# A change to a kernel

A Trainium2 kernel in raw Bass. Each change is traced through the code before it is run; then its result is given, and at the end why.

## The inputs

From the reference program:

~~~python
kernel_name = 'mk_xattn_ffn_d2_seqx_r4_86fa63'
~~~

The reference program's inputs, by name, type and shape:

~~~text
x: float32 [2, 1024, 256]
ctx_1024: float32 [2, 77, 256]
mask_Bx1x1xS2_ik0: int32 [2, 1, 1, 77]
L0_xattn_Wq: float32 [256, 256]
L0_xattn_bq: float32 [256]
L0_xattn_Wk: float32 [256, 256]
L0_xattn_bk: float32 [256]
L0_xattn_Wv: float32 [256, 256]
L0_xattn_bv: float32 [256]
L0_xattn_Wo: float32 [256, 256]
L0_xattn_bo: float32 [256]
L0_ffn_Wq: float32 [256, 1024]
L0_ffn_bq: float32 [1024]
L0_ffn_Wk: float32 [256, 1024]
L0_ffn_bk: float32 [1024]
L0_ffn_Wv: float32 [256, 1024]
L0_ffn_bv: float32 [1024]
L0_ffn_Wr: float32 [256, 16]
L0_ffn_br: float32 [16]
L0_ffn_Wo: float32 [256, 256]
L0_ffn_bo: float32 [256]
L1_ffn_w_router: float32 [256, 8]
L1_ffn_w1: float32 [8, 256, 1024]
L1_ffn_b1: float32 [8, 1024]
L1_ffn_w2: float32 [8, 1024, 256]
L1_ffn_b2: float32 [8, 256]
~~~

## The kernel

This version passes the check below. Parts that the changes do not touch are left out, as marked.

~~~python
from contextlib import ExitStack
import concourse.bass as bass
from concourse import mybir
ALU = mybir.AluOpType
ACT = mybir.ActivationFunctionType
AX = mybir.AxisListType
F32 = mybir.dt.float32
F32R = mybir.dt.float32r
BF16 = mybir.dt.bfloat16
I32 = mybir.dt.int32
U32 = mybir.dt.uint32
P = 128
B, S, D = 2, 1024, 256
KD = D // P
T = B * S // P
CH = 4
NC = T // CH
CW = CH * P
# ... lines 19 to 26 left out
H2, HD2, NA = 16, 64, 4
# ... lines 28 to 30 left out
MT = B * S // P + NE - 1
# ... lines 32 to 36 left out
class Link:
    def __init__(self, eng, sem):
        self.eng, self.sem, self.n, self.reg = eng, sem, 0, 0
    def __call__(self, ins, held=None):
# ... lines 41 to 43 left out
        if held is not None and not isinstance(self.reg, int):
# ... lines 45 to 49 left out
        ins = vec.bn_stats(stats[:, j, :], x)
    link(ins)
    for j in range(len(x_tiles)):
        ins = vec.bn_aggr(mv[:, j, :], stats[:, j, :])
    return ins
def cross_attention(nc, top, t, io):
    with ExitStack() as ctx:
        def sb(name, shape, dt=F32):
            return ctx.enter_context(nc.sbuf_tensor(name, shape, dt))
        def sem(name):
            return top.enter_context(nc.semaphore(name))
        NT = T // B
        W = B * P
# ... lines 63 to 84 left out
        xn, xnT, hT = sb("a_xn", [P, B, D]), sb("a_xnT", [P, KD, W]), sb("a_hT", [P, KD, W])
# ... lines 86 to 108 left out
        def upto(eng, s, i, per, c):
            if not isinstance(i, int) or per * i + c > 0:
                eng.wait_ge(s, i * per + c)
        def reads(n):
            return min(n + 2, NT) + max(n - 2, 0) if isinstance(n, int) else n * 2
        def wide(ps):
            return ps[0:VR].rearrange("p a b -> p (a b)")[:, 0:VC * P]
        block = ctx.enter_context(nc.Block())
        @block.sync
        def _(sp):
# ... lines 119 to 126 left out
            low_half, high_half = slice(0, HP), slice(HP, P)
# ... lines 128 to 137 left out
        def _(act):
# ... lines 139 to 147 left out
            def copy_x(i, n):
                upto(act, xT_ps, i, 2, n + 1)
                act.copy(xnT[:], psX[:]).then_inc(x_read, 1)
            def query_high(i, n):
                upto(act, q_ps, i, 2, n + 1)
                upto(act, q_in, i, 2 * MOVES, MOVES * n)
                for m in range(KD):
                    ins = act.activation(qhi[:, m], psQ[:, m], ACT.Identity, bias=bq[:, m:m + 1], scale=1.0)
# ... lines 156 to 159 left out
            def copy_p(i, g):
                upto(act, pT_ps, i, 2 * U, g + 1)
                b, m = divmod(g % U, KD)
# ... lines 163 to 166 left out
            for m in range(KD):
                for a in range(2):
                    ins = act.activation(kT[:, m, a], psS[m][:, a, 0:B * L].rearrange("p (b l) -> p b l", b=B),
                                         ACT.Identity, bias=bk4[:, m, a:a + 1], scale=HD1 ** -0.5)
# ... lines 171 to 175 left out
            def body(i):
                for g in range(2 * U):
                    c, u = divmod(g, U)
# ... lines 179 to 197 left out
        def _(pool):
# ... lines 199 to 237 left out
            def body(i):
                for g in range(2 * U):
                    c, u = divmod(g, U)
# ... lines 241 to 255 left out
        def _(vec):
            link = Link(vec, dve)
            def variance(i, n):
                at = i * 2 + n
                par = n % 2
                for b in range(B):
                    ins = vec.bn_stats(stats[:, par, b, :], x_all[:, at + b * NT, 0:D])
# ... lines 263 to 267 left out
            def normalise(i, n):
                at = i * 2 + n
                upto(vec, rstd_ready, i, 2, n + 1)
                upto(vec, xT_ps, i, 2, n)
                for b in range(B):
                    ins = vec.tensor_scalar(xn[:, b], x_all[:, at + b * NT, 0:D], mv[:, n % 2, b, 0:1],
# ... lines 274 to 324 left out
            def value_block(i):
                b, m = divmod(i, KD)
# ... lines 327 to 333 left out
            def body(i):
# ... lines 335 to 337 left out
                for g in range(2 * U):
                    c, u = divmod(g, U)
# ... lines 340 to 386 left out
        def _(pe):
# ... lines 388 to 393 left out
            def query(i, n):
                for m in range(KD):
                    for k in range(KD):
                        ins = pe.matmul(psQ[:, m], wq[:, k, m * P:(m + 1) * P], xnT[:, k],
# ... lines 398 to 441 left out
            def repeat_values(i):
                b, m = divmod(i, KD)
# ... lines 444 to 451 left out
            def body(i):
                for g in range(2 * U):
                    c, u = divmod(g, U)
                    b, m = divmod(u, KD)
# ... lines 456 to 462 left out
                    for a in range(2):
                        pe.matmul(psS[m][:, a, 0:GH * L], fill[:], drop[:, b], start=True, stop=False)
                        for part in (kh, kl):
                            ins = pe.matmul(psS[m][:, a, 0:GH * L], qs[c][:, a, m, b * P:(b + 1) * P],
                                            part[:, m, a, b], start=False, stop=(part is kl))
# ... lines 468 to 502 left out
def gate_and_project(nc, top, t, io):
    with ExitStack() as ctx:
        def sb(name, shape, dt=F32):
            return ctx.enter_context(nc.sbuf_tensor(name, shape, dt))
        def sem(name):
            return top.enter_context(nc.semaphore(name))
        x_all, ident, xnT, v_all = t["x_all"], t["ident"], t["xnT"], t["v_all"]
        whead, bqk, bv = t["whead"], t["bqk"], t["bv"]
        NI = B * NA
        head_col = sb("g_head_col", [1, NI], I32)
        bo = sb("g_bo", [P, D])
        bqk_all, bv_all = sb("g_bqk_all", [P, H2]), sb("g_bv_all", [P, H2])
        one, onehot = sb("g_one", [1, P]), sb("g_onehot", [1, NI, H2])
        bsel = sb("g_bsel", [P, 2, NI, H2])
# ... lines 517 to 527 left out
        pick = sb("g_pick", [1, B, NA, H2])
        col = sb("g_col", [1, NI])
        psX = [ctx.enter_context(nc.psum_tensor(f"g_psX{m}", [P, KD, CW], F32)) for m in range(2)]
# ... lines 531 to 541 left out
        def fetch_heads(eng, par):
            eng.wait_ge(col_ready, 1)
            for i in range(par, NI, 2):
                r = eng.value_load(head_col[0:1, i:i + 1], min_val=0, max_val=H2 - 1)
                eng.dma_start(whead[:, i], io["f_w"][:, :, bass.ds(r, 1), :]
                              .rearrange("p k a c -> p k (a c)")).then_inc(w_head[i // NA], 16)
        @block.sync
        def _(sp):
# ... lines 550 to 552 left out
            sp.dma_start(bv_all[0:HD2], io["f_bv"]).then_inc(bias_in, 16)
# ... lines 554 to 556 left out
        def _(pool):
# ... lines 558 to 563 left out
            pool.memset(v_all[:, NI], 0.0)
            pool.memset(whead[:, NI:], 0.0)
            pool.memset(bqk[:, NI:], 0.0)
            pool.memset(bv[:, NI:], 0.0)
# ... lines 568 to 578 left out
        def _(act):
            with act.Fori(0, NC // 2) as h:
                for par in range(2):
                    n = h * 2 + par
                    act.wait_ge(xT_ps, n + 1)
                    for k in range(KD):
                        act.activation(xnT[:, k, bass.ds(n * CW, CW)], psX[par][:, k], ACT.Identity,
# ... lines 586 to 589 left out
            for i in range(T // B):
                act.wait_ge(v_ps, i + 1)
                act.copy(v_all[:, 0:NA, i, :],
                         psV[i % 2][:, 0:NA * HD2].rearrange("p (h d) -> p h d", h=NA)).then_inc(v_sb, 1)
        @block.vector
        def _(vec):
            link = Link(vec, dve)
            vec.memset(bv_all[HD2:P], 0.0)
# ... lines 598 to 607 left out
            vec.tensor_scalar(mean[:], mean[:], 1.0 / S, None, ALU.mult).then_inc(mean_ready, 1)
# ... lines 609 to 628 left out
            link(vec.tensor_scalar(act_h[:], rank[:], NA - 0.5, None, ALU.is_lt))
# ... lines 630 to 633 left out
            part_s = [1, B, NA, H2]
            link(vec.tensor_tensor(pick[:], slot_of[:].unsqueeze(2).to_broadcast(part_s),
                                   num[:, 0:NA].unsqueeze(1).unsqueeze(3).to_broadcast(part_s), ALU.is_equal))
# ... lines 637 to 639 left out
            vec.tensor_tensor(onehot[:], num[:].unsqueeze(1).to_broadcast([1, NI, H2]),
                              col[:].unsqueeze(2).to_broadcast([1, NI, H2]), ALU.is_equal).then_inc(onehot_ready, 1)
# ... lines 642 to 644 left out
            for x, every in enumerate((bqk_all, bv_all)):
                ins = vec.tensor_tensor(bsel[:, x], psB[:, 0:NI * H2].rearrange("p (i h) -> p i h", i=NI),
                                        every[:].unsqueeze(1).to_broadcast([P, NI, H2]), ALU.mult)
            link(ins)
            for x, chosen in enumerate((bv, bqk)):
                ins = vec.tensor_reduce(chosen[:, 0:NI], bsel[:, 1 - x], AX.X, ALU.add)
            link(ins)
            vec.tensor_scalar(bqk[0:HD2], bqk[0:HD2], HD2 ** -0.5, None, ALU.mult)
        @block.tensor
        def _(pe):
            with pe.Fori(0, NC // 2) as h:
                for par in range(2):
                    n = h * 2 + par
                    pe.wait_ge(xn_ready, n + 1)
                    pe.wait_ge(xT_sb, h * 2 * KD)
                    for k in range(KD):
                        for j in range(CH):
                            ins = pe.transpose(psX[par][:, k, j * P:(j + 1) * P], xn[:, par, j, k * P:(k + 1) * P],
                                               ident[:])
                    ins.then_inc(xT_ps, 1)
            pe.wait_ge(mean_ready, 1)
            pe.wait_ge(w_in, 32)
            for b in range(B):
                for k in range(KD):
                    ins = pe.matmul(psG[0:1, b * H2:(b + 1) * H2], mean[:, k, b:b + 1], wr[:, k, :],
                                    start=(k == 0), stop=(k == KD - 1))
            ins.then_inc(logit_ps, 1)
            pe.wait_ge(vpad, 1)
            pe.wait_ge(onehot_ready, 1)
            pe.matmul(psB[:, 0:NI * H2], one[:], onehot[:].rearrange("p i h -> p (i h)"), start=True,
                      stop=True).then_inc(onehot_ps, 1)
            pe.wait_ge(w_head[0], 16 * NA)
            for i in range(T // B):
                if i >= 2:
                    pe.wait_ge(v_sb, i - 1)
                for k in range(KD):
                    ins = pe.matmul(psV[i % 2][:, 0:NA * HD2].rearrange("p (s d) -> p s d", s=NA), xnT[:, k, i * P:(i + 1) * P],
                                    whead[:, 0:NA, k, 2 * HD2:3 * HD2],
                                    start=(k == 0), stop=(k == KD - 1))
                ins.then_inc(v_ps, 1)
def gated_attention(nc, top, t, io):
    with ExitStack() as ctx:
        def sb(name, shape, dt=F32):
            return ctx.enter_context(nc.sbuf_tensor(name, shape, dt))
        def sem(name):
            return top.enter_context(nc.semaphore(name))
        x_all, ident, xnT, v_all = t["x_all"], t["ident"], t["xnT"], t["v_all"]
        whead, bqk, bv = t["whead"], t["bqk"], t["bv"]
        NI = B * NA
        NQ = S // P
        KT = S // P
        HK = KT // 2
        QP = 2
        PER = NQ // QP
        NU = NI * NQ
        NG = NU // QP
        LAG = 3
        MOVES = 6 * 16
        hi = [sb(f"h_hi{i}", [P, CW], F32R) for i in range(2)]
        lo = [sb(f"h_lo{i}", [P, CW], F32R) for i in range(2)]
        qs = [sb(f"h_qs{i}", [P, S], F32R) for i in range(2)]
        kh = [sb(f"h_kh{i}", [P, S], F32R) for i in range(2)]
        kl = [sb(f"h_kl{i}", [P, S], F32R) for i in range(2)]
        vs = [sb(f"h_vs{i}", [P, KT, 2, HD2], F32R) for i in range(2)]
        pr = sb("h_p", [P, 4, S])
        nmx, sm, rs = sb("h_nmx", [P, NU]), sb("h_sm", [P, NU]), sb("h_rs", [P, NU])
        pTh = [sb(f"h_pTh{i}", [P, KT, QP * P], F32R) for i in range(2)]
        pTl = [sb(f"h_pTl{i}", [P, KT, QP * P], F32R) for i in range(2)]
        oT = sb("h_oT", [P, NI // 2 * S])
        olo = sb("h_olo", [HD2, 2, QP * P])
        stats, mhalf = sb("h_stats", [P, CH, 6]), sb("h_mhalf", [P, CH])
        wo = sb("h_wo", [P, NA // 2, D])
        psS = [ctx.enter_context(nc.psum_tensor(f"h_psS{m}", [P, S], F32)) for m in range(2)]
        psT = [ctx.enter_context(nc.psum_tensor(f"h_psT{m}", [P, HK, P], F32)) for m in range(2)]
        psP = ctx.enter_context(nc.psum_tensor("h_psP", [P, 512], F32))
        psO = ctx.enter_context(nc.psum_tensor("h_psO", [P, 512], F32))
        names = ("w_in", "scaled", "qk_ps", "qk_hi", "qk_lo", "qk_in", "vh_ready",
                 "v_ready", "s_ps", "max_ready", "exp_done", "rs_ready", "pn_ready", "pT_ps", "pT_hi", "pT_lo",
                 "o_ps", "o_sb", "y_ps", "y_sb", "dve", "var", "half_s",
                 "v_ps", "v_sb", "olo_s")
        (w_in, scaled, qk_ps, qk_hi, qk_lo, qk_in, vh_ready, v_ready, s_ps, max_ready,
         exp_done, rs_ready, pn_ready, pT_ps, pT_hi, pT_lo, o_ps, o_sb, y_ps, y_sb, dve,
         var_ready, half_ready, v_ps, v_sb, olo_ready) = (sem("h_" + n) for n in names)
        def upto(eng, s, count):
            if count > 0:
                eng.wait_ge(s, count)
        block = ctx.enter_context(nc.Block())
        @block.sync
        def _(sp):
            sp.dma_start(wo[:], io["f_wo"]).then_inc(w_in, 16)
            sp.dma_start(t["ctxT"][:], io["ctxT"]).then_inc(t["c_in"], 16)
            sp.dma_start(t["ctxs"][:], io["ctx"]).then_inc(t["c_in"], 16)
            sp.dma_start(t["wr"][:], io["m_wr"]).then_inc(t["c_in"], 16)
            for p in range(2 * NI):
                i, ch = divmod(p, 2)
                cols = slice(ch * CW, (ch + 1) * CW)
                upto(sp, s_ps, NQ * (i - 1))
                sp.wait_ge(qk_lo, p + 1)
                low_half, high_half = slice(0, HD2), slice(HD2, P)
                sp.dma_start(qs[i % 2][low_half, cols].bitcast(F32), hi[ch][low_half].bitcast(F32)).then_inc(qk_in, 16)
                sp.dma_start(kh[i % 2][low_half, cols].bitcast(F32), hi[ch][high_half].bitcast(F32)).then_inc(qk_in, 16)
                sp.dma_start(kh[i % 2][high_half, cols].bitcast(F32), hi[ch][high_half].bitcast(F32)).then_inc(qk_in, 16)
                sp.dma_start(qs[i % 2][high_half, cols].bitcast(F32), lo[ch][low_half].bitcast(F32)).then_inc(qk_in, 16)
                sp.dma_start(kl[i % 2][low_half, cols].bitcast(F32), lo[ch][high_half].bitcast(F32)).then_inc(qk_in, 16)
                sp.dma_start(kl[i % 2][high_half, cols].bitcast(F32), lo[ch][high_half].bitcast(F32)).then_inc(qk_in, 16)
        @block.gpsimd
        def _(pool):
            def scale_q(b):
                pool.wait_ge(t["w_head"][b], 16 * NA)
                w = whead[:, b * NA:(b + 1) * NA, :, 0:HD2].rearrange("p a k c -> p (a k) c")
                pool.tensor_scalar(w, w, HD2 ** -0.5, 0.0, ALU.mult, ALU.add).then_inc(scaled, 1)
            def split_v(i):
                pool.wait_ge(vh_ready, i + 1)
                pool.tensor_tensor(vs[i % 2][:, :, 1, :], v_all[:, i], vs[i % 2][:, :, 0, :],
                                   ALU.subtract).then_inc(v_ready, 1)
            scale_q(0)
            scale_q(1)
            split_v(0)
            for u in range(NU):
                i, q = divmod(u, NQ)
                pool.wait_ge(rs_ready, u + 1)
                pool.tensor_scalar(pr[:, u % 4], pr[:, u % 4], rs[:, u:u + 1], 0.0, ALU.mult,
                                   ALU.add).then_inc(pn_ready, 1)
                if q == 6 and i + 1 < NI:
                    split_v(i + 1)
            pool.memset(mhalf[:], -0.5).then_inc(half_ready, 1)
            pool.wait_ge(half_ready, 1)
            for n in range(NC):
                pool.wait_ge(var_ready, n + 1)
                pool.tensor_tensor(t["rstd"][:, n * CH:(n + 1) * CH], t["rstd"][:, n * CH:(n + 1) * CH], mhalf[:],
                                   ALU.pow)
        @block.scalar
        def _(act):
            def project(p, ps=psP):
                act.wait_ge(qk_ps, p + 1)
                upto(act, qk_in, MOVES * (p - 1))
                act.activation(hi[p % 2][:], ps[:], ACT.Identity, bias=bqk[:, p // 2:p // 2 + 1],
                               scale=1.0).then_inc(qk_hi, 1)
            def split_v(i):
                upto(act, o_ps, PER * (i - 1))
                act.copy(vs[i % 2][:, :, 0, :], v_all[:, i]).then_inc(vh_ready, 1)
            def high(u):
                for hf in range(2):
                    act.wait_ge(pT_ps, 2 * u + hf + 1)
                    upto(act, o_ps, u // QP - 1)
                    act.copy(pTh[u // QP % 2][:, hf * HK:(hf + 1) * HK, u % QP * P:(u % QP + 1) * P],
                             psT[hf][:]).then_inc(pT_hi, 1)
            def output(g):
                act.wait_ge(o_ps, g + 1)
                act.copy(olo[:, g % 2], psO[HD2:P, 0:QP * P]).then_inc(olo_ready, 1)
            project(0)
            project(1, psO)
            for i in range(KT):
                act.wait_ge(v_ps, i + 1)
                act.copy(v_all[:, NA:2 * NA, i, :],
                         psT[i % 2][:, 0:2].rearrange("p a (s d) -> p (a s) d", d=HD2)).then_inc(v_sb, 1)
                if i == 0:
                    split_v(0)
            for u in range(NU):
                i, q = divmod(u, NQ)
                if u >= LAG:
                    high(u - LAG)
                act.wait_ge(max_ready, u + 1)
                upto(act, pT_ps, 2 * (u - 3))
                act.activation(pr[:, u % 4], psS[u % 2][:], ACT.Exp, bias=nmx[:, u:u + 1], scale=1.0,
# ... lines 810 to 816 stand in the diff
            high(NU - 3)
            output(NG - 3)
            high(NU - 2)
            high(NU - 1)
            output(NG - 2)
            output(NG - 1)
        @block.vector
        def _(vec):
            link = Link(vec, dve)
            def project(p, ps=psP):
                vec.wait_ge(qk_hi, p + 1)
                vec.scalar_tensor_tensor(lo[p % 2][:], ps[:], bqk[:, p // 2:p // 2 + 1], hi[p % 2][:],
                                         ALU.add, ALU.subtract).then_inc(qk_lo, 1)
            def low(u):
                for hf in range(2):
                    vec.wait_ge(pT_hi, 2 * u + hf + 1)
                    part = (slice(None), slice(hf * HK, (hf + 1) * HK), slice(u % QP * P, (u % QP + 1) * P))
                    vec.tensor_tensor(pTl[u // QP % 2][part], psT[hf][:], pTh[u // QP % 2][part],
                                      ALU.subtract).then_inc(pT_lo, 1)
            def output(g):
                vec.wait_ge(olo_ready, g + 1)
                i, r = divmod(g, PER)
                half = slice(i % 2 * HD2, (i % 2 + 1) * HD2)
                at = i // 2 * S + r * QP * P
                vec.scalar_tensor_tensor(oT[half, at:at + QP * P], psO[0:HD2, 0:QP * P], bv[0:HD2, i:i + 1],
                                         olo[:, g % 2], ALU.add, ALU.add).then_inc(o_sb, 1)
            def invert(u):
                vec.wait_ge(exp_done, u + 1)
                vec.reciprocal(rs[:, u:u + 1], sm[:, u:u + 1]).then_inc(rs_ready, 1)
            project(0)
            project(1, psO)
            for u in range(NU):
                i, q = divmod(u, NQ)
                vec.wait_ge(s_ps, u + 1)
                vec.tensor_reduce(nmx[:, u:u + 1], psS[u % 2][:], AX.X, ALU.max, negate=True).then_inc(max_ready, 1)
                if u >= 1:
# ... lines 853 to 860 stand in the diff
            low(NU - 3)
            output(NG - 3)
            low(NU - 2)
            low(NU - 1)
            output(NG - 2)
            output(NG - 1)
            for r in range(T // 2):
                vec.wait_ge(y_ps, r + 1)
                xc = x_all[:, 2 * r:2 * r + 2, 0:D]
                vec.tensor_tensor(xc, (psP, psO)[r % 2][:].rearrange("p (a d) -> p a d", a=2), xc,
                                  ALU.add).then_inc(y_sb, 1)
                if r % 2 == 1:
                    n = r // 2
                    vec.wait_ge(y_sb, r + 1)
                    link(layernorm_stats(vec, link, [x_all[:, n * CH + j, 0:D] for j in range(CH)], stats,
                                         t["mv"][:, n * CH:(n + 1) * CH]))
                    vec.tensor_scalar(t["rstd"][:, n * CH:(n + 1) * CH], t["mv"][:, n * CH:(n + 1) * CH, 1], EPS,
# ... lines 878 to 893 stand in the diff
                    upto(pe, pT_lo, 2 * u + hf - 1)
                    for k in range(HK):
                        ins = pe.transpose(psT[hf][:, k], pr[:, u % 4, (hf * HK + k) * P:(hf * HK + k + 1) * P], ident[:])
                    ins.then_inc(pT_ps, 1)
            def values(g, hf):
                i = g // PER
                if hf == 0:
                    pe.wait_ge(pT_lo, 2 * QP * (g + 1))
                    pe.wait_ge(v_ready, i + 1)
                    upto(pe, o_sb, g)
                for k in range(hf * HK, (hf + 1) * HK):
                    for part in (pTh, pTl):
                        ins = pe.matmul(psO[:, 0:QP * P], vs[i % 2][:, k], part[g % 2][:, k],
# ... lines 907 to 914 stand in the diff
                    pe.wait_ge(v_sb, i - 1)
                for k in range(KD):
                    ins = pe.matmul(psT[i % 2][:, 0:2].rearrange("p a (s d) -> p (a s) d", d=HD2),
                                    xnT[:, k, S + i * P:S + (i + 1) * P], whead[:, NA:2 * NA, k, 2 * HD2:3 * HD2],
                                    start=(k == 0), stop=(k == KD - 1))
                ins.then_inc(v_ps, 1)
            pe.wait_ge(v_sb, KT)
            for u in range(NU):
                i, q = divmod(u, NQ)
                if q == 0:
                    pe.wait_ge(qk_in, 2 * MOVES * (i + 1))
                upto(pe, exp_done, u - 1)
                for hf in range(2):
                    for part in (kh, kl):
# ... lines 929 to 940 stand in the diff
            values(NG - 2, 0)
            transposes(NU - 1)
            values(NG - 2, 1)
            values(NG - 1, 0)
            values(NG - 1, 1)
            pe.wait_ge(w_in, 16)
            pe.wait_ge(o_sb, NG)
            for r in range(T // 2):
                if r >= 2:
                    pe.wait_ge(y_sb, r - 1)
                for j in range(2):
                    b, q = divmod(2 * r + j, NQ)
                    for s in range(NA // 2):
                        ins = pe.matmul((psP, psO)[r % 2][:, j * D:(j + 1) * D],
                                        oT[:, (b * NA // 2 + s) * S + q * P:(b * NA // 2 + s) * S + (q + 1) * P],
                                        wo[:, s, :], start=(s == 0), stop=(s == NA // 2 - 1))
                ins.then_inc(y_ps, 1)
def context_mlp(nc, top, t, io):
    with ExitStack() as ctx:
        def sb(name, shape, dt=F32):
            return ctx.enter_context(nc.sbuf_tensor(name, shape, dt))
        def sem(name):
            return top.enter_context(nc.semaphore(name))
        x_all, ident, table, slot = t["x_all"], t["ident"], t["table"], t["slot"]
        ctxT, ctxs, wr = t["ctxT"], t["ctxs"], t["wr"]
        stats = sb("c_stats", [P, 2, CH, 6])
        mv, rstd = t["mv"], t["rstd"]
        mhalf, mv4, rstd4 = sb("c_mhalf", [P, CH]), sb("c_mv4", [P, T, 2]), sb("c_rstd4", [P, T])
        flat = t["xg"][:].rearrange("p g r -> p (g r)")
        xn = flat[:, 0:2 * CH * D].rearrange("p (s j d) -> p s j d", s=2, j=CH)
        xnT = flat[:, 2 * CH * D:2 * (CH * D + KD * CW)].rearrange("p (s k q) -> p s k q", s=2, k=KD)
        sq, inner, th, g = (sb(f"c_{n}", [L, 2, CW]) for n in ("sq", "inner", "th", "g"))
        lg, e, first, oh, rank, base = (sb(f"c_{n}", [P, T, NE]) for n in ("lg", "e", "first", "oh", "rank", "base"))
        scan = sb("c_scan", [P, 2, T, NE])
        best, tot = sb("c_best", [P, T]), sb("c_tot", [P, T])
        low = sb("c_low", [P, T])
        before, ones = sb("c_before", [P, P]), sb("c_ones", [P, P])
        numi, num = sb("c_numi", [P, 32], I32), sb("c_num", [P, 32])
        steps = sb("c_steps", [P, T])
        tok = sb("c_tok", [P, T], I32)
        fits = sb("c_fits", [P, NE, T])
        tiles, ends = sb("c_tiles", [P, NE]), sb("c_ends", [P, 2, NE])
        slotf = sb("c_slotf", [P, T])
        tabf, done_e = sb("c_tabf", [1, TABLE]), sb("c_done_e", [1, TG, NE])
        blank, cleared = sb("c_blank", [P, ROW]), sem("c_cleared")
        w_high, scattered = sem("c_w_high"), sem("c_scattered")
        t["back"] = [sem(f"c_back{i}") for i in range(2)]
        psX = ctx.enter_context(nc.psum_tensor("c_psX", [P, KD, CW], F32))
        psH = [ctx.enter_context(nc.psum_tensor(f"c_psH{i}", [L, CW], F32)) for i in range(2)]
        psO = ctx.enter_context(nc.psum_tensor("c_psO", [P, CH, D], F32))
        psR = ctx.enter_context(nc.psum_tensor("c_psR", [P, T, NE], F32))
        psC = ctx.enter_context(nc.psum_tensor("c_psC", [P, 2, T, NE], F32))
        names = ("dve", "pool", "consts", "var", "rstd_s", "xn_s", "xT_ps", "xT_sb", "h_ps", "sq_s",
                 "inner_s", "th_s", "g_s", "o_ps", "x_done", "r_ps", "shift", "exp", "oh_s", "count_ps", "slot_s")
        (dve, pool_sem, consts, var_ready, rstd_ready, xn_ready, xT_ps, xT_sb, h_ps, sq_ready, inner_ready,
         th_ready, g_ready, o_ps, x_done, r_ps, shifted, exp_done, oh_ready, count_ps, slot_ready) = (
             sem("c_" + n) for n in names)
        def quarter(q):
            return slice(q * WE // NC, (q + 1) * WE // NC)
        block = ctx.enter_context(nc.Block())
        @block.sync
        def _(sp):
            fetch_expert(sp, t, io, 0)
            sp.wait_ge(t["w_in"], 48)
            fetch_expert(sp, t, io, 1)
            sp.wait_ge(cleared, 1)
            sp.dma_start(t["rows"].rearrange("(g p) r -> p g r", p=P),
                         blank[:].unsqueeze(1).to_broadcast([P, TG, ROW])).then_inc(t["rows_cleared"], 16)
            for x in range(2, 4):
                next_expert(sp, t, io, x)
            sp.wait_ge(scattered, 16 * T)
            rows = t["rows"].rearrange("(g p) r -> p g r", p=P)
            sp.dma_start(t["xg"][:, 0:2], rows[:, 0:2]).then_inc(t["back"][0], 16)
            sp.dma_start(t["xg"][:, 2:TG], rows[:, 2:TG]).then_inc(t["back"][1], 16)
        @block.gpsimd
        def _(pool):
            link = Link(pool, pool_sem)
            link(pool.memset(blank[:], 0.0))
            pool.memset(blank[:, D + 3:], float(2 * B * S)).then_inc(cleared, 1)
            pool.memset(mhalf[:], -0.5)
# ... lines 1021 to 1031 left out
            def low(i):
                x, q = divmod(i, NC)
# ... lines 1034 to 1052 left out
        def _(act):
            def copy_x(i):
# ... lines 1055 to 1057 left out
                act.copy(xnT[:, i % 2], psX[:]).then_inc(xT_sb, 1)
# ... lines 1059 to 1061 left out
            def tanh(n):
                act.wait_ge(inner_ready, n + 1)
                act.activation(th[:, n % 2], inner[:, n % 2], ACT.Tanh, bias=0.0,
                               scale=0.7978845608028654).then_inc(th_ready, 1)
            def high(i):
                x, q = divmod(i, NC)
# ... lines 1068 to 1091 left out
        def _(vec):
# ... lines 1093 to 1112 left out
            def update(n):
                vec.wait_ge(o_ps, n + 1)
                xc = x_all[:, n * CH:(n + 1) * CH, 0:D]
                vec.scalar_tensor_tensor(xc, psO[:], 0.5, xc, ALU.mult, ALU.add).then_inc(x_done, 1)
# ... lines 1117 to 1189 left out
        def _(pe):
# ... lines 1191 to 1199 left out
            def hidden(n):
# ... lines 1201 to 1203 left out
                for k in range(KD):
                    ins = pe.matmul(psH[n % 2][:], ctxT[:, n // (NC // B), k, :], xnT[:, n % 2, k],
                                    start=(k == 0), stop=(k == KD - 1))
                ins.then_inc(h_ps, 1)
            def output(n):
# ... lines 1209 to 1211 left out
                for j in range(CH):
                    ins = pe.matmul(psO[:, j], g[:, n % 2, j * P:(j + 1) * P], ctxs[:, n // (NC // B)],
                                    start=True, stop=True)
                ins.then_inc(o_ps, 1)
            def route(n):
                pe.wait_ge(xT_sb, NC + n + 1)
                for j in range(CH):
                    for k in range(KD):
                        ins = pe.matmul(psR[:, n * CH + j], xnT[:, (NC + n) % 2, k, j * P:(j + 1) * P], wr[:, k],
# ... lines 1221 to 1240 left out
def experts(nc, top, t, io):
    with ExitStack() as ctx:
        def sb(name, shape, dt=F32):
            return ctx.enter_context(nc.sbuf_tensor(name, shape, dt))
        def sem(name):
            return top.enter_context(nc.semaphore(name))
        ident, table, xg, wst, wh, wl = (t[n] for n in ("ident", "table", "xg", "wst", "wh", "wl"))
        bias = t["bias"]
# ... lines 1249 to 1265 left out
        def upto(eng, s, n, per, c):
            if not isinstance(n, int):
                eng.wait_ge(s, n * per + c)
            elif per * n + c > 0:
                eng.wait_ge(s, per * n + c)
        def load(eng, at, top_value, least=0):
            return eng.value_load(table[0:1, bass.ds(at, 1)], min_val=least, max_val=top_value)
# ... lines 1273 to 1284 left out
        def _(pool):
            most = pool.to_reg(B * S - 1)
# ... lines 1287 to 1317 left out
        def _(act):
# ... lines 1319 to 1323 left out
            def body(g):
                x_high(g + 1)
                for hf in range(2):
                    upto(act, hT_ps, g, 2, hf + 1)
                    upto(act, y_ps, g, 1, 0)
                    act.activation(hh[:, hf * FB // 2:(hf + 1) * FB // 2], psT[hf][:], ACT.Relu).then_inc(hh_ready, 1)
            tiles(act, body)
        @block.vector
        def _(vec):
# ... lines 1333 to 1341 left out
            def finish(g):
# ... lines 1343 to 1345 left out
                vec.tensor_tensor(y[:], psY[:, 0:D], bias[:, bass.ds((e % NB) * (FF + D) + FF, D)],
# ... lines 1347 to 1354 left out
            def body(g):
                e = load(vec, g, NE - 1)
                for hf in range(2):
                    upto(vec, h_ps, g, 2, hf + 1)
                    upto(vec, hT_ps, g, 2, 0)
                    vec.tensor_tensor(h[:, hf], psH[hf][:], bias[:, bass.ds((e % NB) * (FF + D) + hf * 512, 512)],
# ... lines 1361 to 1367 left out
                for hf in range(2):
                    upto(vec, hh_ready, g, 2, hf + 1)
                    part = slice(hf * FB // 2, (hf + 1) * FB // 2)
                    vec.scalar_tensor_tensor(hl[:, part], psT[hf][:], 0.0, hh[:, part], ALU.max,
# ... lines 1372 to 1376 left out
        def _(pe):
# ... lines 1378 to 1383 left out
            def hidden(g, e):
                upto(pe, xl_ready, g, 1, 1)
                for hf in range(2):
                    pe.wait_ge(w1_ready, e * 2 + (hf + 1))
                    upto(pe, h_sb, g, 2, hf - 1)
                    for k in range(KD):
                        off = (e % 2) * WE + (k * FF + hf * 512)
                        for n, (x_, w_) in enumerate(((xh, wh), (xl, wh), (xh, wl))):
                            ins = pe.matmul(psH[hf][:], x_[:, k], w_[:].rearrange("p a w -> p (a w)")[:, bass.ds(off, 512)],
                                            start=(k == 0 and n == 0), stop=(k == KD - 1 and n == 2))
                    ins.then_inc(h_ps, 1)
            def transpose_h(g):
                for hf in range(2):
                    upto(pe, h_sb, g, 2, hf + 1)
                    upto(pe, hl_ready, g, 2, hf - 1)
                    for k in range(FB // 2):
                        ins = pe.transpose(psT[hf][:, k], h[:, hf, k * P:(k + 1) * P], ident[:])
# ... lines 1401 to 1426 left out
def fetch_expert(sp, t, io, e):
    sp.dma_start(t["wst"][:, e % 2, 0:KD * FF], io["m_w1"][e]).then_inc(t["w_in"], 16)
    sp.dma_start(t["wst"][:, e % 2, KD * FF:WE], io["m_w2"][e]).then_inc(t["w_in"], 16)
    sp.dma_start(t["bias"][:, e % NB * (FF + D):(e % NB + 1) * (FF + D)], io["m_b"][e]).then_inc(t["w_in"], 16)
def program(nc, io):
    with ExitStack() as top:
        def sb(name, shape, dt=F32):
            return top.enter_context(nc.sbuf_tensor(name, shape, dt))
# ... lines 1435 to 1442 left out
        with ExitStack() as attention:
            for name, shape, dt in (("xnT", [P, KD, B * S], F32), ("v_all", [P, B * NA + 1, S // P, HD2], F32),
                                    ("whead", [P, B * NA + 2, KD, 3 * HD2], F32),
                                    ("bqk", [P, B * NA + 1], F32),
                                    ("bv", [P, B * NA + 1], F32)):
# ... lines 1448 to 1450 left out
        for name, shape, dt in (("wst", [P, 2, WE], F32), ("wh", [P, 2, WE], F32R), ("wl", [P, 2, WE], F32R),
                                ("xg", [P, TG, ROW], F32), ("bias", [P, NB * (FF + D)], F32)):
# ... lines 1453 to 1455 left out
def kernel(**inputs):
# ... lines 1457 to 1467 left out
    arrays = {
# ... lines 1469 to 1481 left out
        "f_w": np.concatenate([blocks(a[f"L0_ffn_W{n}"]).reshape(P, KD, H2, HD2) for n in "qkv"], -1),
        "f_wr": blocks(a["L0_ffn_Wr"]), "f_br": a["L0_ffn_br"][None],
        "f_bqk": np.concatenate([a[f"L0_ffn_b{n}"].reshape(H2, HD2).T for n in "qk"], 0),
        "f_bv": a["L0_ffn_bv"].reshape(H2, HD2).T,
# ... lines 1486 to 1492 left out
    io["out"] = nc.dram_tensor("out", (B * S, D), F32, kind="ExternalOutput").ap()
    program(nc, io)
    r = run_bass_kernel_spmd(nc, [{f"in_{k}": v for k, v in arrays.items()}], core_ids=[0])
    return r.results[0]["out"].reshape(B, S, D)
~~~

## The check

Each version is built for the chip and then run in the instruction-level simulator with its race detector on. The run must end, and the outputs must be finite and agree with the reference within bounds. A version can fail by a data race, a semaphore race, a deadlock, NaN or inf, wrong values, a read of memory that it has not written, or a refusal by the build. The simulator fills memory that was never written with NaN and refuses most reads of bytes that still belong to an earlier tile. The race detector takes semaphore waits and drains, with what follows from them, as order. Queue order serves between TensorE's matmuls and transposes, except in the row-tile case below; on another engine it does not order a compute instruction's write after an earlier compute instruction's read, whatever the distance. It also counts as data races, when nothing orders them, two engines on one PSUM bank and 32-partition quadrant, reads included; two matmuls from different row tiles of one tiling mode into one bank and quadrant; and two Pool instructions in which different Q7 cores both read or both write the same 16 partitions, the cores being counted from each operand's start partition. A wait on an engine's compute instruction covers its earlier compute instructions. Most reads of SBUF or PSUM bytes last written under another tensor's name are refused, padding included.

## Change 1, to the kernel above

~~~diff
--- before.py
+++ after.py
@@ -810,7 +810,7 @@
                                accum_out=sm[:, u:u + 1]).then_inc(exp_done, 1)
                 if u % 2 == 0 and u >= 6:
                     output((u - 6) // 2)
-                if q in (1, 4) and i + 1 < NI:
+                if q in (2, 6) and i + 1 < NI:
                     project(2 * (i + 1) + q // 4)
                 if q == 5 and i + 1 < NI:
                     split_v(i + 1)
@@ -853,8 +853,8 @@
                     invert(u - 1)
                 if u >= LAG:
                     low(u - LAG)
-                if q in (2, 5) and i + 1 < NI:
-                    project(2 * (i + 1) + q // 5)
+                if q in (3, 7) and i + 1 < NI:
+                    project(2 * (i + 1) + q // 4)
                 if u % 2 == 0 and u >= 6:
                     output((u - 6) // 2)
             invert(NU - 1)
@@ -878,16 +878,18 @@
                                       None, ALU.add).then_inc(var_ready, 1)
         @block.tensor
         def _(pe):
-            def project(p, ps=psP):
+            def project(p, piece, ps=psP):
                 i, ch = divmod(p, 2)
-                pe.wait_ge(scaled, i // NA + 1)
-                if ps is psP:
-                    upto(pe, qk_lo, p)
-                for k in range(KD):
-                    at = i // NA * S + ch * CW
-                    ins = pe.matmul(ps[:], whead[:, i, k, 0:2 * HD2], xnT[:, k, at:at + CW],
-                                    start=(k == 0), stop=(k == KD - 1))
-                ins.then_inc(qk_ps, 1)
+                hf, k = divmod(piece, KD)
+                if piece == 0:
+                    pe.wait_ge(scaled, i // NA + 1)
+                    if ps is psP:
+                        upto(pe, qk_lo, p)
+                cols, at = slice(hf * CW // 2, (hf + 1) * CW // 2), i // NA * S + ch * CW
+                ins = pe.matmul(ps[:, cols], whead[:, i, k, 0:2 * HD2], xnT[:, k, at + cols.start:at + cols.stop],
+                                start=(k == 0), stop=(k == KD - 1))
+                if piece == 2 * KD - 1:
+                    ins.then_inc(qk_ps, 1)
             def transposes(u):
                 for hf in range(2):
                     pe.wait_ge(pn_ready, u + 1)
@@ -907,8 +909,9 @@
                                         start=(k == 0 and part is pTh), stop=(k == KT - 1 and part is pTl))
                 if hf == 1:
                     ins.then_inc(o_ps, 1)
-            project(0)
-            project(1, psO)
+            for p, ps in ((0, psP), (1, psO)):
+                for piece in range(2 * KD):
+                    project(p, piece, ps)
             pe.wait_ge(t["w_head"][1], 16 * NA)
             for i in range(KT):
                 if i >= 2:
@@ -929,12 +932,19 @@
                         ins = pe.matmul(psS[u % 2][:, hf * CW:(hf + 1) * CW], qs[i % 2][:, q * P:(q + 1) * P],
                                         part[i % 2][:, hf * CW:(hf + 1) * CW], start=(part is kh), stop=(part is kl))
                 ins.then_inc(s_ps, 1)
+                upcoming = 2 * (i + 1) + q // 4 if i + 1 < NI else None
+                if upcoming and q % 4 == 2:
+                    project(upcoming, 3)
                 if u >= LAG:
                     transposes(u - LAG)
+                if upcoming and q % 4 == 1:
+                    project(upcoming, 1)
                 if u >= 5:
                     values((u - 5) // 2, (u - 5) % 2)
-                if q in (0, 3) and i + 1 < NI:
-                    project(2 * (i + 1) + q // 3)
+                if upcoming and q % 4 == 0:
+                    project(upcoming, 0)
+                if upcoming and q % 4 == 1:
+                    project(upcoming, 2)
             transposes(NU - 3)
             values(NG - 3, 1)
             transposes(NU - 2)
~~~

### Trace

1. The diff, hunk by hunk.
- ACT loop: `project` moves from q in (1, 4) to q in (2, 6). It reads psP, writes `hi`, waits on qk_ps and qk_in, and increments qk_hi.
- DVE loop: `project` moves from q in (2, 5) to (3, 7), and its index changes from q // 5 to q // 4. It reads psP and `hi`, writes `lo`, and increments qk_lo.
- PE `project`: takes a `piece` 0..3, one matmul of 256 columns each. Its waits sit only in piece 0 and the qk_ps increment only in piece 3.
- PE preamble: all four pieces for p=0 into psP, then for p=1 into psO.
- PE loop: piece 3 before `transposes` at q%4==2, piece 1 after `transposes` at q%4==1, piece 0 after `values` at q%4==0, piece 2 after `values` at q%4==1.

2. Piece order. With NQ = 1024/128 = 8 and NI = 8, `upcoming = 2 * (i + 1) + q // 4`. For i=0, q=0..3 gives p=2 and q=4..7 gives p=3. The PE stream is: u=0 piece 0; u=1 piece 1 then 2; u=2 piece 3; u=4 piece 0 of p=3; u=5 pieces 1 and 2; u=6 piece 3. Middle trip i=3: p=8 at q=0,1,2 and p=9 at q=4,5,6. Last trip i=6: p=14 and 15. At i=7 `upcoming` is None. It is never 0 otherwise, so the truth test drops nothing. All four pieces are issued once each, ascending.

3. Indices. ACT at q=2 calls project(2(i+1)+0), and at q=6 project(2(i+1)+1). DVE at q=3 has 3//4=0 and at q=7 has 7//4=1. All three engines name the same p, and qk_ps, qk_hi and qk_lo count one per p up to 16, as each wait of p+1 expects.

4. Piece arithmetic. `hf, k = divmod(piece, KD)` with KD=2 gives (0,0),(0,1),(1,0),(1,1). `cols` is 0:256 or 256:512 of CW=512. `at` starts at i//NA*1024 + ch*512, so the moving slice stays inside 2048 columns: p=15 piece 3 reads 1024+512+256=1792 to 2048. Operands keep the old dtypes and the stationary slice is still 128 by 128, so legality is unchanged.

5. Does splitting the accumulation lose a partial sum? psP is [P,512] F32, one whole 2 KiB bank. Piece 0 starts, piece 1 accumulates; only then does piece 2 start. The Trainium skill's PSUM page says a first matmul clears written bits over the whole bank and not data, so the finished columns 0:256 survive and piece 3 adds to columns whose bits piece 2 set. An interleaving of both halves' open groups would be fatal, but here the first is finished. Between pieces the PE writes psS (two banks each), psT (one each) and psO. Those are 4+2+1 banks beside psP's one, eight in all, so no other start reaches psP.

6. Could the PE overwrite psP while ACT or DVE reads it? Piece 0 has `upto(pe, qk_lo, p)`: DVE has finished p-1. DVE waited `qk_hi` p, so ACT's read of p-1 is ordered before too. Pieces 1 to 3 have no waits but follow piece 0 on the same in-order engine. ACT reads only after qk_ps p+1, attached to piece 3; matmuls complete in program order, so that covers all four. ACT and DVE reads of the same bank are ordered by qk_hi. For p=2, `upto(qk_lo, 2)` also covers p=1, which sat in psO; psO's later first write by `values` at u=5 comes after this wait.

7. The SBUF buffers. ACT's write of hi[p%2] waits qk_in ≥ 96(p-1), covering the six moves of sets 0..p-2, each issued after qk_lo. DVE's write of lo[p%2] follows qk_hi p+1 and so inherits that wait. Could set p-1's increments help meet that count? Set p-1 needs only qk_lo p, which the PE's piece 0 of p demands, so it may be in flight; the threshold, the sets and that relation stand exactly as before the moves, since no wait or increment in the chain changed. The new positions add no second source to any semaphore.

8. Deadlock at piece 0, q=4. Let u0=8i. PE at the end of u0+4 needs DVE's project in iteration u0+3. That needs s_ps for u0+3, exp(u0+2), low(u0) and qk_hi. low(u0) needs ACT's high(u0) in its iteration u0+3, fed by PE's transposes(u0) in iteration u0+3, already issued. qk_hi comes from ACT at u0+2, fed by piece 3 at u0+2. Before that project, ACT runs output((u0-4)/2), which needs o_ps from values((u0-3)//2, 1) on PE at u0+2, also already issued. No edge points past the blocked place.

9. Deadlock at the block edge. PE at the head of u0 waits `qk_in` ≥ 192(i+1), which needs both sets of head i, hence DVE's project(2i+1), now at q=7, iteration u0-1, the last one possible. DVE there needs S(u0-1), exp(u0-2), and low(u0-4). ACT's high(u0-4) in iteration u0-1 needs transposes(u0-4), issued by PE in u0-1, and o_ps ≥ (u0-4)/2 - 1 = u0/2-3. Values through iteration u0-2 reach g=(u0-8)/2, giving u0/2-3 exactly. qk_hi comes from ACT at u0-2, after piece 3 at u0-2. SP's set waits s_ps ≥ 8(i-1), long met. The chain closes, at the cost of a PE stall for the move.

10. Piece 0 at q=0 waits qk_lo ≥ 2(i+1), already implied by the qk_in wait of the same iteration. For u=0, DVE's project(0) and project(1) precede its loop.

11. Other waits around the moved calls. ACT's split_v(i+1) at q=5 now precedes the odd project; it needs o_ps ≥ 4i, met by values(4i-1, 1) at PE iteration 8i+4. PE values hf=0 at u0+3 needs o_sb ≥ (u0-2)/2, from DVE output((u0-4)/2) in iteration u0+2; its olo comes from ACT's output, which stands before ACT's project there. values at u0+1, which precedes piece 2, needs low(u0-3) from DVE iteration u0: reachable. The next piece 3 waits on nothing of its own.

12. The tail. The output projection reuses psP after `pe.wait_ge(o_sb, NG)`; DVE's last project (p=15, i=6, q=7) is far earlier on DVE, and ACT's read is covered through qk_hi.

13. Weighing. The riskiest new access is piece 0 of the next p writing psP while the readers have moved later; `upto(pe, qk_lo, p)` closes it. The tightest schedule is the qk_in wait at each block head, which step 9 closes. Nothing found points at failure; the forecast is a pass.

Verdict before the run: it passes the check (chance of passing: 93 in 100).

### Result

The version passed the check.

## Why change 1 passed

A near version failed with a data race:

~~~text
PsumBankConflict: PSUM bank conflict (core 0): Activation READ(h_psP) and the earlier PE WRITE(h_psP) both use PSUM bank 6, partitions 0-31, and nothing orders them: the earlier instruction is PE instruction #697 and engine Activation is only synchronized with PE instructions through #695.
Prior Instruction I-3848 :  PE Matmult out=[dt.float32@h_psP_set+256:[[512, 128], [1, 256]]] in=[dt.float32@xnT_set+2304:[[4096, 128], [1, 256]], dt.float32@whead_set+192:[[3840, 128], [1, 128]]] start_tensor_calc=False stop_tensor_calc=True tile_size=(128, 128) tile_position=(0, 0)  update:S[h_qk_ps]++1
[cut]
~~~

From that version to this one (the hunks that bear on the fault; 7 others are left out):

~~~diff
--- before.py
+++ after.py
@@ -778,9 +776,9 @@
         @block.scalar
         def _(act):
-            def project(p, hf, ps=psP):
-                act.wait_ge(qk_ps, 2 * p + hf + 1)
+            def project(p, ps=psP):
+                act.wait_ge(qk_ps, p + 1)
                 upto(act, qk_in, MOVES * (p - 1))
-                act.activation(hi[p % 2][:, half_cols(hf)], ps[:, half_cols(hf)], ACT.Identity,
-                               bias=bqk[:, p // 2:p // 2 + 1], scale=1.0).then_inc(qk_hi, 1)
+                act.activation(hi[p % 2][:], ps[:], ACT.Identity, bias=bqk[:, p // 2:p // 2 + 1],
+                               scale=1.0).then_inc(qk_hi, 1)
             def split_v(i):
                 upto(act, o_ps, PER * (i - 1))
@@ -795,7 +793,6 @@
                 act.wait_ge(o_ps, g + 1)
                 act.copy(olo[:, g % 2], psO[HD2:P, 0:QP * P]).then_inc(olo_ready, 1)
-            for p, ps in ((0, psP), (1, psO)):
-                for hf in range(2):
-                    project(p, hf, ps)
+            project(0)
+            project(1, psO)
             for i in range(KT):
                 act.wait_ge(v_ps, i + 1)
@@ -884,16 +879,15 @@
         @block.tensor
         def _(pe):
-            def project(p, hf, k, ps=psP):
+            def project(p, piece, ps=psP):
                 i, ch = divmod(p, 2)
-                if k == 0:
+                hf, k = divmod(piece, KD)
+                if piece == 0:
                     pe.wait_ge(scaled, i // NA + 1)
                     if ps is psP:
-                        upto(pe, qk_lo, 2 * p + hf - 1 if p > 2 else 0)
-                    if p == 2:
-                        pe.wait_ge(qk_lo, 2)
-                at = i // NA * S + ch * CW + hf * CW // 2
-                ins = pe.matmul(ps[:, half_cols(hf)], whead[:, i, k, 0:2 * HD2], xnT[:, k, at:at + CW // 2],
+                        upto(pe, qk_lo, p)
+                cols, at = slice(hf * CW // 2, (hf + 1) * CW // 2), i // NA * S + ch * CW
+                ins = pe.matmul(ps[:, cols], whead[:, i, k, 0:2 * HD2], xnT[:, k, at + cols.start:at + cols.stop],
                                 start=(k == 0), stop=(k == KD - 1))
-                if k == KD - 1:
+                if piece == 2 * KD - 1:
                     ins.then_inc(qk_ps, 1)
             def transposes(u):
@@ -917,7 +911,6 @@
                     ins.then_inc(o_ps, 1)
             for p, ps in ((0, psP), (1, psO)):
-                for hf in range(2):
-                    for k in range(KD):
-                        project(p, hf, k, ps)
+                for piece in range(2 * KD):
+                    project(p, piece, ps)
             pe.wait_ge(t["w_head"][1], 16 * NA)
             for i in range(KT):
~~~

The easiest break is the PSUM bank. `h_psP` is one 2 KiB bank, and each projection into it (all but p=1, which goes to psO) is now four matmuls. The rule comes from the check, the message and the Trainium skill's PSUM page: two engines on one bank and quadrant need an order, even at disjoint columns.

The order holds in both directions. `if piece == 2 * KD - 1:` puts the qk_ps increment on the fourth matmul only, so `act.wait_ge(qk_ps, p + 1)` covers every write. `upto(pe, qk_lo, p)` at piece 0 holds the next write until DVE has finished, and DVE's wait on qk_hi brings ACT's read with it.

The near version incremented under `if k == KD - 1:`, once per half, and ACT waited `2 * p + hf + 1`. ACT could therefore read columns 0:256 while PE wrote 256:512. The message's PE write fits that: `h_psP_set+256`, xnT offset 2304 (k=1, column 256) and whead offset 192 (head 0, k=1) give p=0, hf=1, k=1, in the opening projections. Synchronisation "through #695" against write #697 fits a first-half increment two matmuls earlier. The Activation instruction's id is not printed; it is likely `project(0, 0)`.

The trace in hindsight. The forecast was right. Step 6 decided it: the increment sits on piece 3, ACT waits for it, and piece 0 waits for DVE. Step 5 rightly keeps the first half's group closed before the second starts.

Step 7 is false in "Set p-1 needs only qk_lo p": SP also runs `upto(sp, s_ps, NQ * (i - 1))`, a real wait from head 2 on. The conclusion does not depend on it.

The pass settles steps 8 to 11 on deadlock and step 7's hi and lo reuse in the simulator. Whether set p-1's DMA increments could meet the qk_in count early on a chip is not run.

To carry over. When a projection into one PSUM bank is cut into pieces, check that the count the reader waits for is reached only after the last piece and that the next first piece waits for the last reader. Disjoint columns of the bank do not separate the engines.
